# A change to a kernel

A Trainium2 kernel in raw Bass. Each change is traced through the code before it is run; then its result is given, and at the end why.

## The inputs

From the reference program:

~~~python
kernel_name = 'mk_adj_resnorm_d2_adj_r2_29b0ca'
~~~

The reference program's inputs, by name, type and shape:

~~~text
x: float32 [4096, 128]
adj: float32 [4096, 4096]
L0_gnn_W: float32 [128, 128]
L0_gnn_a: float32 [4, 64]
L1_gnn_x2: float32 [4096, 128]
L1_gnn_eps1: float32 [1]
L1_gnn_eps2: float32 [1]
L1_gnn_W1: float32 [3, 128, 128]
L1_gnn_b1: float32 [3, 128]
L1_gnn_W2: float32 [3, 128, 128]
L1_gnn_b2: float32 [3, 128]
L1_gnn_Wm: float32 [128, 256]
L1_gnn_bm: float32 [128]
~~~

## The kernel

This version passes the check below. Parts that the changes do not touch are left out, as marked.

~~~python
from contextlib import ExitStack
import concourse.bass as bass
from concourse import mybir
F32 = mybir.dt.float32
F16 = mybir.dt.float16
F8 = mybir.dt.float8e4
U8 = mybir.dt.uint8
I32 = mybir.dt.int32
ALU = mybir.AluOpType
ACT = mybir.ActivationFunctionType
X = mybir.AxisListType.X
RMAX = bass.bass_isa.ReduceOp.max
P = 128
Q = 32
NB = P // Q
K = 4
MASK_BYTE = 64.0
MASK_ONE = 2.0
STEP_GAIN = 2.0 ** 60
HP_TOP = 2.0 ** 15
Y_GAIN = 2.0 ** 10
RING = 4
PARTS = 3
ACT_STEPS = 10
ACT_FIRST = 9
EARLY = 2
SLOPE = 0.2
LN_EPS = 1e-5
def gat_gin_resnorm_kernel(nc, x, adj, w, a, x2, eps1, eps2, w1, b1, w2, b2, wm, bm, out):
    N, F = x.shape
    H, FH = a.shape[0], a.shape[1] // 2
    NT = N // P
    NC = NT // K
    CH = K * P
    JB = N // NB
    G = FH + 1
    HB = 4 * G
    AZ = H * HB
    AX = AZ + H * G
    ACC = AX + F
    BANK0 = 3 * HB
    L = w1.shape[0]
    with ExitStack() as ctx:
        def sb(name, shape, dt):
            return ctx.enter_context(nc.sbuf_tensor(name, shape, dt))
        def sem(name):
            return ctx.enter_context(nc.semaphore(name))
        KEPT = 2
        s_dram = nc.dram_tensor("s_rows", [H, N], F32).ap()
        mask_dram = nc.dram_tensor("mask_words", [NC - KEPT, P, NC * CH], I32).ap()
        x2s_dram = nc.dram_tensor("x2_sums", [NC, P, K * F], F32).ap()
        xs = sb("xs", [P, NT, F], F32)
        parts = sb("parts", [P, NT, 2, 2 * H * G + F], F16)
        rows = sb("rows", [P, 2, NB, JB], F32)
        mask = sb("mask", [P, 2, NB * JB], U8)
        maskT = sb("maskT", [P, 2, NC, CH], I32)
        ring = sb("ring", [P, RING, H, CH], I32)
        s_all = sb("s_all", [P, 2, H, CH], F32)
        sums = sb("sums", [P, K, ACC], F32)
        ident = sb("ident", [P, P], F32)
        wext = sb("wext", [P, F + 2 * H], F32)
        ds = sb("ds", [P, NT, 2 * H], F32)
        dneg = sb("dneg", [P, NT, H], F32)
        dbig = sb("dbig", [P, NT, H], F32)
        uw = sb("uw", [P, 2, NT, H], F32)
        top = sb("top", [P, H + 1], F32)
        topall = sb("topall", [P, H + 1], F32)
# ... lines 68 to 84 left out
        ps = ctx.enter_context(nc.psum_tensor("ps", [P, 8, 512], F32))
# ... lines 86 to 95 left out
            "p (t f) -> p t f", f=F)
        s_rows = s_all[:].rearrange("p r h i -> p (r h i)")[0:H, :]
        flat_sums = sums[:].rearrange("p t n -> p (t n)")
        w_a = flat_sums[:, 0:F].rearrange("p (h f) -> p h f", h=H)
        a_all = flat_sums[:, F:F + H * 2 * FH].rearrange("p (h f) -> p h f", h=H)
        vz = flat_sums[:, ACC * K - 2 * NT * H:ACC * K].rearrange("p (q t h) -> p q t h", q=2, h=H)
        vz_den = flat_sums[:, ACC * K - 4 * NT * H:ACC * K - 2 * NT * H].rearrange(
            "p (q t h) -> p q t h", q=2, h=H)
        own = F + H * 2 * FH
        part = [place.rearrange("p (t g) -> p t g", g=G) for place in (
            flat_sums[:, own:own + NT * G], flat_sums[:, own + NT * G:own + 2 * NT * G],
            flat_ring[:, H * CH:H * CH + NT * G])]
        ypart = rows[:, 0].rearrange("p b j -> p (b j)").bitcast(F16).rearrange(
            "p (c q k f) -> p c q k f", q=2, k=K, f=F)
        x2s = rows[:, 1].rearrange("p b j -> p (b j)")[:, 0:2 * K * F].rearrange(
            "p (r k f) -> p r k f", r=2, f=F)
        hid = s_all[:].rearrange("p r h i -> p (r h) i")
        res = flat_sums[:, 0:3 * K * F].rearrange("p (r k f) -> p r k f", r=3, f=F)
        ring8 = ring[:].rearrange("p r h i -> p (r h i)").bitcast(U8).rearrange(
            "p (r h i k) -> p r h i k", r=RING, h=H, k=K)
        ringf8 = ring[:].rearrange("p r h i -> p (r h i)").bitcast(F8).rearrange(
            "p (r h i k) -> p r h i k", r=RING, h=H, k=K)
        maskTf8 = maskT[:].rearrange("p r c i -> p (r c i)").bitcast(F8).rearrange(
            "p (r c i k) -> p r c i k", r=2, c=NC, k=K)
        x_v = x.rearrange("(b c w k) f -> b w c (k f)", b=NB, c=NC, w=Q)
        x2_v = x2.rearrange("(b c w k) f -> b w c (k f)", b=NB, c=NC, w=Q)
        out_v = out.rearrange("(b c w k) f -> c b w (k f)", b=NB, c=NC, w=Q)
        adj_v = adj.rearrange("(B c w k) (b j) -> c k b w B j", B=NB, c=NC, w=Q, b=NB)
        ring_v = [ring[:, 2 * r:2 * r + 2].rearrange("p r h i -> p (r h i)") for r in range(2)]
        ringTf8 = [ring_v[r].bitcast(F8).rearrange("p (c i k) -> p c i k", c=NC, k=K) for r in range(2)]
        gin_masks = [maskTf8[:, r] for r in range(2)] + ringTf8
        mask_v = [maskT[:, r].rearrange("p c i -> p (c i)") for r in range(2)]
        s_v = s_dram.rearrange("h (c i) -> c h i", i=CH)
        x_landed = sem("x_landed")
        w_landed = sem("w_landed")
        gin_w_landed = sem("gin_w_landed")
        x2_landed = sem("x2_landed")
        adj_landed = [sem(f"adj_landed{r}") for r in range(2)]
        s_stored = sem("s_stored")
        xw_top = sem("xw_top")
        s_landed = [sem(f"s_landed{r}") for r in range(2)]
        mask_stored = sem("mask_stored")
        x2s_stored = sem("x2s_stored")
        x2s_landed = [sem(f"x2s_landed{r}") for r in range(2)]
        ring_landed = sem("ring_landed")
        mask_landed = [sem(f"mask_landed{r}") for r in range(2)]
        out_stored = sem("out_stored")
        ident_zero = sem("ident_zero")
        ident_ready = sem("ident_ready")
        topall_ready = sem("topall_ready")
        wext_ready = sem("wext_ready")
        pe_pro = sem("pe_pro")
        act_pro = sem("act_pro")
        dve_pro = sem("dve_pro")
        chain = sem("chain")
        vz_ready = sem("vz_ready")
        uw_ready = sem("uw_ready")
        exp_ready = sem("exp_ready")
        vz_scaled = sem("vz_scaled")
        part_ready = sem("part_ready")
        den_cols = sem("den_cols")
        first_ready = sem("first_ready")
        second_ready = sem("second_ready")
        masked = sem("masked")
        turned = sem("turned")
        act_steps = sem("act_steps")
        dve_steps = sem("dve_steps")
        b_ready = sem("b_ready")
        b_used = sem("b_used")
        acc_done = sem("acc_done")
        act_evac = sem("act_evac")
        dve_evac = sem("dve_evac")
        g_chain = sem("g_chain")
        den_ready = sem("den_ready")
        rden_ready = sem("rden_ready")
        combined = sem("combined")
# ... lines 172 to 195 left out
        passed = sem("passed")
        def wait(eng, s, value):
            if not isinstance(value, int) or value > 0:
                eng.wait_ge(s, value)
        def wait_apart(eng, counts):
            for q, v in counts:
                wait(eng, q, v)
            eng.sem_inc(passed, 1)
        def attention_chunks(eng, chunk):
            chunk(0, 0)
            chunk(1, 1)
            with eng.Fori(0, (NC - 4) // 2) as i:
                chunk(i * 2 + 2, 0)
                chunk(i * 2 + 3, 1)
            chunk(NC - 2, 0)
            chunk(NC - 1, 1)
        def s_there(n, par):
            return s_landed[par], (n + (2 - par)) * 8
        def gin_chunks(eng, step):
            for p in range(KEPT):
                step(p, NC - KEPT + p, p)
            with eng.Fori(0, (NC - KEPT) // 2) as i:
                step(i * 2 + 2, i * 2, 0)
                step(i * 2 + 3, i * 2 + 1, 1)
# ... lines 220 to 223 left out
        def combine_sums(eng, n, tiles, settle):
# ... lines 225 to 231 left out
            for q in range(2):
                last = eng.tensor_tensor(
                    full[:, t0:t1, :, 2 * q, :], full[:, t0:t1, :, 2 * q, :],
                    uw[:, q, bass.ds(n * K + t0, t1 - t0), :].unsqueeze(3).to_broadcast(
                        [P, t1 - t0, H, G]), ALU.mult)
            settle(last)
            return eng.tensor_tensor(full[:, t0:t1, :, 0, :], full[:, t0:t1, :, 0, :],
                                     full[:, t0:t1, :, 2, :], ALU.add)
        def rows_of(buf, n, tiles):
            return buf[:, bass.ds(n * K + tiles[0], len(tiles)), :].rearrange("p t (h g) -> p t h g", h=H)
        def attention_output(eng, n, tiles):
            t0, t1 = tiles[0], tiles[-1] + 1
            return eng.tensor_tensor(g_out[:, t0:t1], full[:, t0:t1, :, 0, 0:FH],
                                     rden[:, t0:t1].unsqueeze(3).to_broadcast([P, t1 - t0, H, FH]), ALU.mult)
        steps = [(k, h) for k in range(K) for h in range(H)]
        def act_count(n, c):
            if not (isinstance(n, int) and n == 0):
                return ACT_STEPS
            return len(steps) if c == 0 else ACT_FIRST if c < NC - K else ACT_STEPS
        pool_tiles, dve_tiles = (0,), tuple(range(1, K))
        def operand(eng, j):
            h, q = j // 2, j % 2
            eng.tensor_copy(part[j % PARTS][:, :, FH], vz_den[:, q, :, h]).then_inc(den_cols, 1)
            eng.tensor_tensor(part[j % PARTS][:, :, 0:FH], xw[:, :, h * FH:(h + 1) * FH],
                              vz[:, q, :, h:h + 1].to_broadcast([P, NT, FH]),
                              ALU.mult).then_inc(part_ready, 1)
        block = ctx.enter_context(nc.Block())
        @block.sync
        def _(sp):
            sp.dma_start(wext[:, 0:F], w).then_inc(w_landed, 16)
            sp.dma_start(a_all, a.partition_broadcast(P)).then_inc(w_landed, 16)
            for b in range(NB):
                sp.dma_start(xs[b * Q:(b + 1) * Q, :, :].rearrange("p (c k) f -> p c (k f)", k=K),
                             x_v[b]).then_inc(x_landed, 16)
            def load_tile(c, t):
                for b in (0, 2, 1, 3):
                    sp.dma_start(rows[b * Q:(b + 1) * Q, t % 2, :, :],
                                 adj_v[c, t, b]).then_inc(adj_landed[t % 2], 16)
            def load_s(n, par):
                sp.dma_start(s_all[:, par, :, :], s_v[n].partition_broadcast(P)).then_inc(s_landed[par], 16)
            def store_x2_sums(n):
                sp.wait_ge(dve_evac, n * K + K)
                sp.dma_start(x2s_dram[n].rearrange("p (k f) -> p k f", k=K),
                             sums[:, :, AX:ACC]).then_inc(x2s_stored, 16)
            def load_chunk(n, par):
                early, last = (isinstance(n, int) and n == m for m in (1, NC - 1))
                for t in range(K):
                    if t == 2 and not last:
                        sp.wait_ge(turned, n * K)
                        sp.dma_start(mask_dram[n - 1], mask_v[1 - par]).then_inc(mask_stored, 16)
                    if t == 2 and not early:
                        sp.wait_ge(act_steps, (n - 1) * NC)
                        sp.wait_ge(dve_steps, (n - 1) * NC)
                        load_s(n, par)
                        store_x2_sums(n - 2)
                    sp.wait_ge(masked, n * K + t - 1)
                    load_tile(n, t)
            for b in range(NB):
                sp.dma_start(x2raw[b * Q:(b + 1) * Q, :, :].rearrange("p (c k) f -> p c (k f)", k=K),
                             x2_v[b]).then_inc(x2_landed, 16)
            load_tile(0, 0)
            load_tile(0, 1)
            for l in range(L):
                sp.dma_start(wraw[:, l, :], w1[l]).then_inc(gin_w_landed, 16)
                sp.dma_start(wraw[:, L + l, :], w2[l]).then_inc(gin_w_landed, 16)
            sp.dma_start(wraw[:, 2 * L:2 * L + 2, :],
                         wm.rearrange("o (q i) -> o q i", q=2)).then_inc(gin_w_landed, 16)
            with nc.allow_non_contiguous_dma("a bias per partition"):
                sp.dma_start(bias[:, 0:L], b1.rearrange("l f -> f l")).then_inc(gin_w_landed, 16)
                sp.dma_start(bias[:, L:2 * L], b2.rearrange("l f -> f l")).then_inc(gin_w_landed, 16)
            sp.dma_start(bm_all[:], bm.partition_broadcast(P)).then_inc(gin_w_landed, 16)
            sp.dma_start(eps_all[:, 0:1], eps1.partition_broadcast(P)).then_inc(gin_w_landed, 16)
            sp.dma_start(eps_all[:, 1:2], eps2.partition_broadcast(P)).then_inc(gin_w_landed, 16)
            sp.wait_ge(s_stored, 16)
            load_s(0, 0)
            for t in (2, 3):
                sp.wait_ge(masked, t - 1)
                load_tile(0, t)
            load_s(1, 1)
            load_chunk(1, 1)
            with sp.Fori(0, (NC - 4) // 2) as i:
                load_chunk(i * 2 + 2, 0)
                load_chunk(i * 2 + 3, 1)
            load_chunk(NC - 2, 0)
            load_chunk(NC - 1, 1)
            sp.wait_ge(masked, NC * K)
            def load_x2_sums(c, r):
                sp.dma_start(x2s[:, r].rearrange("p k f -> p (k f)"), x2s_dram[c]).then_inc(x2s_landed[r], 16)
            def store(p, c):
                sp.wait_ge(o_ready, p + 1)
                for b in range(NB):
                    sp.dma_start(out_v[c, b], res[b * Q:(b + 1) * Q, 2, :, :].rearrange("p k f -> p (k f)")
                                 ).then_inc(out_stored, 16)
            store_x2_sums(NC - 2)
            sp.wait_ge(x2s_stored, 16 * (NC - KEPT + 1))
            load_x2_sums(NC - KEPT, 0)
            sp.wait_ge(mask_stored, 16 * (NC - KEPT))
            sp.wait_ge(b_used, NC * NC)
            for r in range(2):
                sp.dma_start(ring_v[r], mask_dram[r]).then_inc(ring_landed, 16)
            store_x2_sums(NC - 1)
            sp.wait_ge(x2s_stored, 16 * NC)
            load_x2_sums(NC - 1, 1)
            for r in range(2):
                sp.wait_ge(gin_done, r + 1)
                load_x2_sums(r, r)
            store(0, NC - KEPT)
            sp.wait_ge(gin_done, 3)
            sp.dma_start(mask_v[0], mask_dram[2]).then_inc(mask_landed[0], 16)
            load_x2_sums(2, 0)
            store(1, NC - 1)
            sp.wait_ge(gin_done, 4)
            sp.dma_start(mask_v[1], mask_dram[3]).then_inc(mask_landed[1], 16)
            load_x2_sums(3, 1)
            store(2, 0)
            for p in (6, 7):
                sp.wait_ge(gin_done, p - 1)
                sp.dma_start(mask_v[p % 2], mask_dram[p - KEPT]).then_inc(mask_landed[p % 2], 16)
                load_x2_sums(p - KEPT, p % 2)
                store(p - 3, p - 3 - KEPT)
            with sp.Fori(5, NC) as p:
                store(p, p - KEPT)
            sp.wait_ge(out_stored, NC * 16 * NB)
        @block.gpsimd
        def _(pool):
            pool.memset(ident[:], 0.0).then_inc(ident_zero, 1)
            pool.wait_ge(ident_zero, 1)
            pool.affine_select(out=ident[:], in_=ident[:], compare_op=ALU.not_equal, fill=1.0, base=0,
                               pattern=[[-1, P]], channel_multiplier=1).then_inc(ident_ready, 1)
            pool.wait_ge(x2_top, 1)
            pool.partition_all_reduce(x2top[:, 1:2], x2top[:, 0:1], P, RMAX).then_inc(x2_topall, 1)
            pool.wait_ge(dve_pro, NC + 1)
            pool.partition_all_reduce(topall[:], top[:], P, RMAX).then_inc(topall_ready, 1)
            pool.wait_ge(vz_scaled, 1)
            pool.wait_ge(pe_pro, 3 * NC)
            for j in range(2 * H):
                wait(pool, second_ready, j + 1 - PARTS)
                operand(pool, j)
            def combine(n, tiles=tuple(range(K))):
                base = n * 5
                made = [0]
                def settle(ins):
                    ins.then_inc(g_chain, 1)
                    made[0] += 1
                    wait_apart(pool, [(g_chain, base + made[0])])
                pool.wait_ge(act_evac, n * K + K)
                pool.wait_ge(dve_evac, n * K + K)
                combine_sums(pool, n, tiles, settle).then_inc(den_ready, 1)
                pool.wait_ge(den_ready, n + 1)
                pool.wait_ge(rden_ready, n + 1)
                settle(attention_output(pool, n, tiles))
                t0, t1 = tiles[0], tiles[-1] + 1
                pool.tensor_scalar(neg[:, t0:t1], g_out[:, t0:t1], 0.0, None,
                                   ALU.min).then_inc(neg_ready, 1)
                settle(pool.tensor_scalar(g_out[:, t0:t1], g_out[:, t0:t1], 0.0, -1.0,
                                          ALU.max, ALU.add))
                pool.tensor_tensor(rows_of(xs, n, tiles), rows_of(xs, n, tiles), g_out[:, t0:t1],
                                   ALU.add).then_inc(x_added, 1)
                wait_apart(pool, [(x_added, n + 1), (elu_exp, n + 1)])
                pool.tensor_tensor(rows_of(xs, n, tiles), rows_of(xs, n, tiles), neg[:, t0:t1],
                                   ALU.add).then_inc(combined, 1)
            pool.wait_ge(uw_ready, 2)
            combine(0)
            combine(1)
            with pool.Fori(2, NC - 2) as n:
                combine(n)
            combine(NC - 2)
            combine(NC - 1, pool_tiles)
        @block.tensor
        def _(pe):
            pe.wait_ge(ident_ready, 1)
            pe.wait_ge(x_landed, 16 * NB)
            for g in range(NC):
                for k in range(K):
                    last = pe.transpose(ps[:, g, k * P:(k + 1) * P], xs[:, g * K + k, :], ident[:])
                last.then_inc(pe_pro, 1)
            pe.wait_ge(wext_ready, 1)
            for g in range(NC):
                pe.wait_ge(act_pro, g + 1)
                if g >= 4:
# ... lines 412 to 433 left out
            def add_x2(par, t, c, k, start, stop):
                for q in range(2):
                    mm = pe.matmul(ps[:, 2 * t + 1, HB + H * G:HB + H * G + F],
                                   maskTf8[:, par, c, t * P:(t + 1) * P, k], x2part[:, q, c * K + k, :],
                                   start=(start and q == 0), stop=stop, skip_group_check=True)
                return mm
            wait_apart(pe, [(x2_second, 1)])
            for t in range(K):
                wait_apart(pe, [(turned, t + 1)])
                for c in range(NC):
                    for k in range(K):
                        add_x2(0, t, c, k, c == 0 and k == 0, c == NC - 1 and k == K - 1)
            pe.wait_ge(second_ready, 2 * H)
            def attend(n, par):
                first = isinstance(n, int) and n == 0
                for c in range(NC):
                    m = n * NC + c
                    wait_apart(pe, [(b_ready, m + 1)])
                    for t in range(K):
# ... lines 453 to 455 left out
                        for k in range(K):
                            cols = slice(t * P, (t + 1) * P)
                            for h in range(H):
                                bank, at = (2 * t, h * HB) if h < 3 else (2 * t + 1, 0)
                                mm = pe.matmul(ps[:, bank, at:at + HB], ringf8[:, c % RING, h, cols, k],
                                               head_parts[:, c * K + k, h],
                                               start=(c == 0 and k == 0 and
                                                      (h == 0 or h == 3 and not first)),
                                               stop=(c == NC - 1 and k == K - 1), skip_group_check=True)
                            if t == K - 1 and k == K - 1:
                                mm.then_inc(b_used, 1)
                            done = c == NC - 1 and k == K - 1
                            width = H * G if first else H * G + F
                            for r in range(2):
                                mm = pe.matmul(ps[:, 2 * t + 1, HB:HB + width],
# ... lines 471 to 476 left out
            def layers(n):
                def layer(l):
                    for q in range(2):
                        pe.wait_ge(hid_ready, n * (2 * L + 2) + 2 * l + q + 1)
                        pe.matmul(ps[:, 4 + q, :], wt[:, q * L + l, :], hid[:, 2 * q + l % 2, :],
                                  start=True, stop=True).then_inc(mlp_done, 1)
                def merge():
                    pe.wait_ge(hid_ready, n * (2 * L + 2) + 2 * L + 2)
                    wait(pe, sum_ready, n)
                    for k in range(K):
                        for q in range(2):
                            mm = pe.matmul(ps[:, 6, k * F:(k + 1) * F],
                                           hid[:, 2 * q + L % 2, k * P:(k + 1) * P], wt[:, 2 * L + q, :],
                                           start=(k == 0 and q == 0), stop=(q == 1), skip_group_check=True)
                    mm.then_inc(merged, 1)
                return [lambda l=l: layer(l) for l in range(L)] + [merge]
            def add_neighbours(c, par, masks):
                for k in range(K):
                    for q in range(2):
                        pe.matmul(ps[:, 2 * par, :], ypart[:, c, q, k, :], masks[:, c, :, k],
                                  start=(c == 0 and k == 0 and q == 0),
                                  stop=(c == NC - 1 and k == K - 1 and q == 1))
            def turn_x2_sums(p, par):
                pe.wait_ge(x2s_landed[par], p * 8 + (16 - 8 * par))
                for k in range(K):
                    mm = pe.transpose(ps[:, 2 * par + 1, k * P:(k + 1) * P], x2s[:, par, k, :], ident[:])
                mm.then_inc(gin_done, 1)
            def gather(p, par, masks, landed, work, every):
                wait_apart(pe, [landed,
                                (hid_ready, p * (2 * L + 2) + (2 - 2 * (2 * L + 2)))])
                for c in range(NC):
                    add_neighbours(c, par, masks)
                    if work and c % every == every - 1:
                        work.pop(0)()
                turn_x2_sums(p, par)
# ... lines 512 to 529 left out
        def _(act):
# ... lines 531 to 555 left out
            def greater(n, par, c, k, h):
                return act.activation(ringf8[:, c % RING, h, :, k], s_all[:, par, h, :], ACT.Relu,
                                      bias=dbig[:, c * K + k, h:h + 1], scale=STEP_GAIN, saturate=False)
# ... lines 559 to 572 left out
            def elu_exponential(n):
                act.wait_ge(neg_ready, n + 1)
                act.activation(neg, neg, ACT.Exp).then_inc(elu_exp, 1)
            def evacuate(n):
                wait(act, combined, n)
                for t in range(K):
                    act.wait_ge(acc_done, n * K + (t + 1))
                    act.activation(sums[:, t, 0:BANK0], ps[:, 2 * t, 0:BANK0],
                                   ACT.Copy).then_inc(act_evac, 1)
            def compare(n, par):
                first, second, final = (isinstance(n, int) and n == m for m in (0, 1, NC - 1))
                for c in range(NC):
                    m = n * NC + c
                    if first and c == 1:
                        act.wait_ge(second_ready, 2 * H)
                    if first and c == 2:
                        act.wait_ge(x2_second, 1)
                    if c == 0 and not (isinstance(n, int) and n < 2):
                        elu_exponential(n - 2)
                    if c == (2 if second else 3) and not first:
                        evacuate(n - 1)
                    counts = [(b_used, m + (1 - RING))]
                    if c == 0:
                        counts.append(s_there(n, par))
                    wait_apart(act, counts)
                    begin = EARLY * (2 * H - 2) if first and c == 0 else 0
                    for k, h in steps[begin:act_count(n, c)]:
                        last = greater(n, par, c, k, h)
                    last.then_inc(act_steps, 1)
                if final:
                    elu_exponential(n - 1)
            attention_chunks(act, compare)
            def root(made):
                act.wait_ge(var_ready, made)
                t = (made - 1) * (NT - K)
                act.activation(std[:, t:t + (NT - K if made == 1 else K)],
                               var[:, t:t + (NT - K if made == 1 else K)], ACT.Sqrt).then_inc(std_ready, 1)
            def y_first_part(c):
                act.wait_ge(y_ready, c + 1)
                act.activation(ypart[:, c, 0], xs[:, c * K:(c + 1) * K, :], ACT.Copy,
                               scale=Y_GAIN).then_inc(y_first, 1)
            root(1)
# ... lines 615 to 621 left out
            def gin_layers(n, c, par):
                act.wait_ge(gin_done, n + 1)
                for q in range(2):
                    wait(act, merged, n)
                    act.activation(hid[:, 2 * q, :], ps[:, 2 * par + q, :], ACT.Copy,
                                   scale=gain[:, q:q + 1]).then_inc(hid_ready, 1)
# ... lines 628 to 637 left out
        def _(dve):
            links = [0]
            def link(ins):
                links[0] += 1
                ins.then_inc(chain, 1)
                dve.wait_ge(chain, links[0])
            dve.wait_ge(w_landed, 32)
            wv = wext[:, 0:F].rearrange("p (h f) -> p h f", h=H)
            for q, at in ((1, F), (0, F + H)):
                link(dve.tensor_tensor(w_a, wv, a_all[:, :, q * FH:(q + 1) * FH], ALU.mult))
                last = dve.tensor_reduce(wext[:, at:at + H], w_a, X, ALU.add)
                if q == 1:
                    link(last)
            last.then_inc(wext_ready, 1)
            dve.memset(ln_eps[:], LN_EPS)
            dve.wait_ge(x2_landed, 16 * NB)
            dve.tensor_reduce(x2top[:, 0:1], x2raw.rearrange("p t f -> p (t f)"), X, ALU.max,
                              apply_absolute_value=True).then_inc(x2_top, 1)
# ... lines 656 to 666 left out
            dve.wait_ge(xw_top, NC)
            dve.tensor_reduce(top[:, H:H + 1], top_xw[:], X, ALU.max)
            dve.tensor_reduce(top[:, 0:H], ds[:, :, 0:H].rearrange("p t h -> p h t"), X,
                              ALU.max).then_inc(dve_pro, 1)
            dve.wait_ge(x2_topall, 1)
            link(dve.tensor_scalar(x2top[:, 1:2], x2top[:, 1:2], 1e-30, None, ALU.max))
            dve.tensor_scalar(x2top[:, 4:5], x2top[:, 1:2], 1.0 / (HP_TOP * MASK_ONE), None, ALU.mult)
            link(dve.tensor_scalar(x2top[:, 3:4], x2top[:, 1:2], 1.0 / HP_TOP, None, ALU.mult))
            dve.reciprocal(x2top[:, 2:3], x2top[:, 3:4]).then_inc(x2_scale, 1)
            dve.tensor_scalar(dneg[:], ds[:, :, 0:H], -1.0, None, ALU.mult)
            link(dve.tensor_scalar(dbig[:], ds[:, :, 0:H], STEP_GAIN, None, ALU.mult))
            def turn(n, par, t):
                s = n * K + t
                dve.wait_ge(adj_landed[t % 2], (n * 2 + (t // 2 + 1)) * 16 * NB)
                wait(dve, turned, s - 1)
                dve.tensor_scalar(mask[:, t % 2, :], rows[:, t % 2, :, :].rearrange("p b j -> p (b j)"),
                                  0.0, MASK_BYTE, ALU.is_gt, ALU.mult).then_inc(masked, 1)
                dve.wait_ge(masked, s + 1)
                dve.transpose(
                    maskT[:, par, :, t * P:(t + 1) * P].rearrange("p c (b i) -> p b c i", b=NB),
                    mask[:, t % 2, :].bitcast(I32).rearrange("p (b c w) -> p b c w", b=NB, w=Q)
                ).then_inc(turned, 1)
            dve.wait_ge(topall_ready, 1)
            dall = topall[:, 0:H].unsqueeze(1).to_broadcast([P, NT, H])
            link(dve.tensor_tensor(ds[:, :, H:2 * H], ds[:, :, H:2 * H], dall, ALU.add))
            dve.tensor_tensor(ds[:, :, 0:H], ds[:, :, 0:H], dall, ALU.subtract).then_inc(exp_ready, 1)
            dve.tensor_scalar(uw[:, 0], ds[:, :, H:2 * H], 1.0 - SLOPE, 0.0, ALU.mult,
                              ALU.min).then_inc(exp_ready, 1)
            dve.tensor_scalar(uw[:, 1], ds[:, :, H:2 * H], 1.0 - SLOPE, 0.0, ALU.mult,
                              ALU.max).then_inc(exp_ready, 1)
            link(dve.tensor_scalar(topall[:, H:H + 1], topall[:, H:H + 1], 1e-30, None, ALU.max))
            link(dve.reciprocal(hscale[:], topall[:, H:H + 1]))
            turn(0, 0, 0)
            dve.wait_ge(vz_ready, 2)
            link(dve.tensor_scalar(vz_den, vz, HP_TOP, None, ALU.mult))
            dve.tensor_scalar(vz, vz_den, hscale[:, 0:1], None, ALU.mult).then_inc(vz_scaled, 1)
            turn(0, 0, 1)
            dve.wait_ge(x2_first, 1)
            dve.scalar_tensor_tensor(out=x2part[:, 1], in0=x2raw, scalar=x2top[:, 2:3], in1=x2part[:, 0],
                                     op0=ALU.mult, op1=ALU.subtract).then_inc(x2_second, 1)
            for j in range(2 * H):
                h, q = j // 2, j % 2
# ... lines 709 to 713 left out
            def evacuate(n):
                wait(dve, combined, n)
                wait(dve, x2s_stored, n * 16)
                for t in range(K):
                    dve.wait_ge(acc_done, n * K + (t + 1))
                    dve.tensor_copy(sums[:, t, BANK0:ACC], ps[:, 2 * t + 1, 0:ACC - BANK0]).then_inc(dve_evac, 1)
            def reciprocals(n, tiles=tuple(range(K)), made=0):
                t0, t1 = tiles[0], tiles[-1] + 1
                dve.tensor_scalar(rden[:, t0:t1], full[:, t0:t1, :, 0, FH], hscale[:, 0:1], None,
                                  ALU.mult).then_inc(den_scaled, 1)
                dve.wait_ge(den_scaled, n + (1 + made))
                return dve.reciprocal(rden[:, t0:t1], rden[:, t0:t1])
            def row_statistics(n):
                for k in range(K):
                    last = dve.bn_stats(stats[:, bass.ds(n * K + k, 1), :].rearrange("p a s -> p (a s)"),
                                        xs[:, bass.ds(n * K + k, 1), :].rearrange("p a f -> p (a f)"))
                return last
            def mask_group(n, par, c):
                m = n * NC + c
                dve.wait_ge(act_steps, m + 1)
                dve.wait_ge(dve_steps, m + 1)
                dve.tensor_tensor(ring[:, c % RING], ring[:, c % RING],
                                  maskT[:, par, c:c + 1, :].to_broadcast([P, H, CH]),
                                  ALU.bitwise_and).then_inc(b_ready, 1)
            def compare(n, par):
                first, second, final = (isinstance(n, int) and n == m for m in (0, 1, NC - 1))
                for c in range(NC):
                    m = n * NC + c
                    if first and c == 2:
                        dve.wait_ge(x2_second, 1)
                    if c == (2 if second else 3) and not first:
                        evacuate(n - 1)
                    wait(dve, b_used, m + (1 - RING))
                    if c == 0:
                        dve.wait_ge(*s_there(n, par))
                        dve.wait_ge(turned, n * K + K)
                    if first and c == 0:
                        dve.sem_inc(dve_steps, 1)
                    else:
                        for k, h in steps[act_count(n, c):]:
                            last = dve.tensor_scalar(
                                ring8[:, c % RING, h, :, k], s_all[:, par, h, :],
                                dneg[:, c * K + k, h:h + 1], MASK_BYTE, ALU.is_gt, ALU.mult)
                        last.then_inc(dve_steps, 1)
                    if c > 0:
                        mask_group(n, par, c - 1)
                    if c == 1 and not (isinstance(n, int) and n < 2):
                        dve.wait_ge(combined, n - 1)
                        row_statistics(n - 2).then_inc(stats_ready, 1)
                    if c == 6 and not first:
                        dve.wait_ge(den_ready, n)
                        reciprocals(n - 1).then_inc(rden_ready, 1)
                    if c >= NC - K and not final:
                        if c == NC - K:
                            wait(dve, acc_done, n * K)
                            wait(dve, mask_stored, n * 16)
                        turn(n + 1, 1 - par, c - (NC - K))
                mask_group(n, par, NC - 1)
                if final:
                    dve.wait_ge(combined, n)
                    row_statistics(n - 1).then_inc(stats_ready, 1)
            dve.wait_ge(second_ready, 2 * H)
            attention_chunks(dve, compare)
            def row_moments(t0, t1):
                mm, dd, vv = mean[:, t0:t1], spread[:, t0:t1], var[:, t0:t1]
                dve.tensor_tensor(mm, stats[:, t0:t1, 1], stats[:, t0:t1, 4], ALU.add)
                dve.tensor_tensor(dd, stats[:, t0:t1, 1], stats[:, t0:t1, 4], ALU.subtract)
                link(dve.tensor_tensor(vv, stats[:, t0:t1, 2], stats[:, t0:t1, 5], ALU.add))
                dve.tensor_scalar(mm, mm, 0.5, None, ALU.mult)
                dve.tensor_tensor(dd, dd, dd, ALU.mult)
                link(dve.tensor_scalar(vv, vv, 1.0 / F, LN_EPS, ALU.mult, ALU.add))
                dve.scalar_tensor_tensor(out=vv, in0=dd, scalar=0.25, in1=vv, op0=ALU.mult,
                                         op1=ALU.add).then_inc(var_ready, 1)
            def y_rows(c):
                for t in range(c * K, (c + 1) * K):
                    last = dve.tensor_scalar(xs[:, t, :], xs[:, t, :], mean[:, t:t + 1], rstd[:, t:t + 1],
                                             ALU.subtract, ALU.mult)
                last.then_inc(y_ready, 1)
            def y_rest(c):
                dve.wait_ge(y_first, c + 1)
                dve.scalar_tensor_tensor(out=ypart[:, c, 1], in0=xs[:, c * K:(c + 1) * K, :], scalar=Y_GAIN,
                                         in1=ypart[:, c, 0], op0=ALU.mult,
                                         op1=ALU.subtract).then_inc(y_second, 1)
            dve.wait_ge(stats_ready, NC - 1)
            row_moments(0, NT - K)
            dve.wait_ge(gin_w_landed, 16 * (2 * L + 6))
            dve.tensor_scalar(gain[:, 0:1], eps_all[:, 0:1], 2.0, 1.0 / (Y_GAIN * MASK_ONE), ALU.add, ALU.mult)
            dve.tensor_scalar(gain[:, 1:2], eps_all[:, 1:2], 2.0, x2top[:, 4:5], ALU.add, ALU.mult)
            dve.wait_ge(std_ready, 1)
            link(dve.reciprocal(rstd[:, 0:NT - K], std[:, 0:NT - K]))
# ... lines 804 to 817 left out
            dve.wait_ge(den_ready, NC)
            reciprocals(NC - 1, pool_tiles, 1).then_inc(rden_ready, 1)
            dve.tensor_scalar(neg[:, t0:t1], g_out[:, t0:t1], 0.0, None,
                              ALU.min).then_inc(neg_rest, 1)
# ... lines 822 to 838 left out
            def finish(n, c, par):
                cen, o = res[:, 0], res[:, 2]
                base = links[0]
                wait(dve, o_ready, n)
                dve.wait_ge(merged, n + 1)
                dve.tensor_tensor(cen, ps[:, 6, :].rearrange("p (k f) -> p k f", k=K),
# ... lines 845 to 855 left out
                dve.wait_ge(chain, n * 2 + (base + 2))
                wait(dve, out_stored, n * (16 * NB))
                for k in range(K):
                    last = dve.tensor_scalar(o[:, k, :], cen[:, k, :], moments[:, k, 0:1], rstd[:, k:k + 1],
                                             ALU.subtract, ALU.mult)
                last.then_inc(o_ready, 1)
            gin_chunks(dve, finish)
_INS = ['x', 'adj', 'L0_gnn_W', 'L0_gnn_a', 'L1_gnn_x2', 'L1_gnn_eps1', 'L1_gnn_eps2', 'L1_gnn_W1',
        'L1_gnn_b1', 'L1_gnn_W2', 'L1_gnn_b2', 'L1_gnn_Wm', 'L1_gnn_bm']
_OUTS = [((4096, 128), 'float32')]
def kernel(**inputs):
# ... lines 867 to 872 left out
    for name in _INS:
        a = _np.ascontiguousarray(inputs[name])
        arrays[f"in_{name}_dram"] = a
        args.append(nc.dram_tensor(f"in_{name}_dram", a.shape, _mybir.dt.from_np(a.dtype), kind="ExternalInput").ap())
    for i, (shape, dtype) in enumerate(_OUTS):
        dt = _mybir.dt.from_np(_np.dtype(dtype))
        args.append(nc.dram_tensor(f"out_{i}_dram", shape, dt, kind="ExternalOutput").ap())
# ... lines 880 to 884 left out
~~~

## The check

Each version is built for the chip and then run in the instruction-level simulator with its race detector on. The run must end, and the outputs must be finite and agree with the reference within bounds. A version can fail by a data race, a semaphore race, a deadlock, NaN or inf, wrong values, a read of memory that it has not written, or a refusal by the build. The simulator fills memory that was never written with NaN and refuses most reads of bytes that still belong to an earlier tile.

## Change 1, to the kernel above

~~~diff
--- before.py
+++ after.py
@@ -14,9 +14,9 @@
 Q = 32
 NB = P // Q
 K = 4
-MASK_BYTE = 64.0
-MASK_ONE = 2.0
-STEP_GAIN = 2.0 ** 60
+MASK_BYTE = 56.0
+MASK_ONE = 1.0
+STEP_GAIN = 2.0 ** 90
 HP_TOP = 2.0 ** 15
 Y_GAIN = 2.0 ** 10
 RING = 4
@@ -51,8 +51,7 @@
         x2s_dram = nc.dram_tensor("x2_sums", [NC, P, K * F], F32).ap()
         xs = sb("xs", [P, NT, F], F32)
         parts = sb("parts", [P, NT, 2, 2 * H * G + F], F16)
-        rows = sb("rows", [P, 2, NB, JB], F32)
-        mask = sb("mask", [P, 2, NB * JB], U8)
+        mask = sb("mask", [P, 2 * K, NB * JB], F8)
         maskT = sb("maskT", [P, 2, NC, CH], I32)
         ring = sb("ring", [P, RING, H, CH], I32)
         s_all = sb("s_all", [P, 2, H, CH], F32)
@@ -105,9 +104,9 @@
         part = [place.rearrange("p (t g) -> p t g", g=G) for place in (
             flat_sums[:, own:own + NT * G], flat_sums[:, own + NT * G:own + 2 * NT * G],
             flat_ring[:, H * CH:H * CH + NT * G])]
-        ypart = rows[:, 0].rearrange("p b j -> p (b j)").bitcast(F16).rearrange(
+        ypart = mask[:, 0:K, :].rearrange("p s j -> p (s j)").bitcast(F16).rearrange(
             "p (c q k f) -> p c q k f", q=2, k=K, f=F)
-        x2s = rows[:, 1].rearrange("p b j -> p (b j)")[:, 0:2 * K * F].rearrange(
+        x2s = mask[:, K:2 * K, :].rearrange("p s j -> p (s j)").bitcast(F32)[:, 0:2 * K * F].rearrange(
             "p (r k f) -> p r k f", r=2, f=F)
         hid = s_all[:].rearrange("p r h i -> p (r h) i")
         res = flat_sums[:, 0:3 * K * F].rearrange("p (r k f) -> p r k f", r=3, f=F)
@@ -130,7 +129,7 @@
         w_landed = sem("w_landed")
         gin_w_landed = sem("gin_w_landed")
         x2_landed = sem("x2_landed")
-        adj_landed = [sem(f"adj_landed{r}") for r in range(2)]
+        adj_landed = [sem(f"adj_landed{r}") for r in range(2 * K)]
         s_stored = sem("s_stored")
         xw_top = sem("xw_top")
         s_landed = [sem(f"s_landed{r}") for r in range(2)]
@@ -156,7 +155,6 @@
         den_cols = sem("den_cols")
         first_ready = sem("first_ready")
         second_ready = sem("second_ready")
-        masked = sem("masked")
         turned = sem("turned")
         act_steps = sem("act_steps")
         dve_steps = sem("dve_steps")
@@ -263,10 +261,6 @@
             for b in range(NB):
                 sp.dma_start(xs[b * Q:(b + 1) * Q, :, :].rearrange("p (c k) f -> p c (k f)", k=K),
                              x_v[b]).then_inc(x_landed, 16)
-            def load_tile(c, t):
-                for b in (0, 2, 1, 3):
-                    sp.dma_start(rows[b * Q:(b + 1) * Q, t % 2, :, :],
-                                 adj_v[c, t, b]).then_inc(adj_landed[t % 2], 16)
             def load_s(n, par):
                 sp.dma_start(s_all[:, par, :, :], s_v[n].partition_broadcast(P)).then_inc(s_landed[par], 16)
             def store_x2_sums(n):
@@ -275,22 +269,17 @@
                              sums[:, :, AX:ACC]).then_inc(x2s_stored, 16)
             def load_chunk(n, par):
                 early, last = (isinstance(n, int) and n == m for m in (1, NC - 1))
-                for t in range(K):
-                    if t == 2 and not last:
-                        sp.wait_ge(turned, n * K)
-                        sp.dma_start(mask_dram[n - 1], mask_v[1 - par]).then_inc(mask_stored, 16)
-                    if t == 2 and not early:
-                        sp.wait_ge(act_steps, (n - 1) * NC)
-                        sp.wait_ge(dve_steps, (n - 1) * NC)
-                        load_s(n, par)
-                        store_x2_sums(n - 2)
-                    sp.wait_ge(masked, n * K + t - 1)
-                    load_tile(n, t)
+                if not last:
+                    sp.wait_ge(turned, n * K)
+                    sp.dma_start(mask_dram[n - 1], mask_v[1 - par]).then_inc(mask_stored, 16)
+                if not early:
+                    sp.wait_ge(act_steps, (n - 1) * NC)
+                    sp.wait_ge(dve_steps, (n - 1) * NC)
+                    load_s(n, par)
+                    store_x2_sums(n - 2)
             for b in range(NB):
                 sp.dma_start(x2raw[b * Q:(b + 1) * Q, :, :].rearrange("p (c k) f -> p c (k f)", k=K),
                              x2_v[b]).then_inc(x2_landed, 16)
-            load_tile(0, 0)
-            load_tile(0, 1)
             for l in range(L):
                 sp.dma_start(wraw[:, l, :], w1[l]).then_inc(gin_w_landed, 16)
                 sp.dma_start(wraw[:, L + l, :], w2[l]).then_inc(gin_w_landed, 16)
@@ -304,9 +293,6 @@
             sp.dma_start(eps_all[:, 1:2], eps2.partition_broadcast(P)).then_inc(gin_w_landed, 16)
             sp.wait_ge(s_stored, 16)
             load_s(0, 0)
-            for t in (2, 3):
-                sp.wait_ge(masked, t - 1)
-                load_tile(0, t)
             load_s(1, 1)
             load_chunk(1, 1)
             with sp.Fori(0, (NC - 4) // 2) as i:
@@ -314,7 +300,7 @@
                 load_chunk(i * 2 + 3, 1)
             load_chunk(NC - 2, 0)
             load_chunk(NC - 1, 1)
-            sp.wait_ge(masked, NC * K)
+            sp.wait_ge(turned, NC * K)
             def load_x2_sums(c, r):
                 sp.dma_start(x2s[:, r].rearrange("p k f -> p (k f)"), x2s_dram[c]).then_inc(x2s_landed[r], 16)
             def store(p, c):
@@ -358,6 +344,15 @@
             pool.wait_ge(ident_zero, 1)
             pool.affine_select(out=ident[:], in_=ident[:], compare_op=ALU.not_equal, fill=1.0, base=0,
                                pattern=[[-1, P]], channel_multiplier=1).then_inc(ident_ready, 1)
+            def load_chunk(n):
+                for t in range(K):
+                    if n >= 2:
+                        pool.wait_ge(turned, (n - 2) * K + t + 1)
+                    for b in (0, 2, 1, 3):
+                        pool.dma_start(mask[b * Q:(b + 1) * Q, n % 2 * K + t, :].rearrange(
+                            "w (b j) -> w b j", b=NB), adj_v[n, t, b]).then_inc(adj_landed[n % 2 * K + t], 16)
+            pool.wait_ge(x_landed, 16 * NB)
+            load_chunk(0)
             pool.wait_ge(x2_top, 1)
             pool.partition_all_reduce(x2top[:, 1:2], x2top[:, 0:1], P, RMAX).then_inc(x2_topall, 1)
             pool.wait_ge(dve_pro, NC + 1)
@@ -390,13 +385,13 @@
                 wait_apart(pool, [(x_added, n + 1), (elu_exp, n + 1)])
                 pool.tensor_tensor(rows_of(xs, n, tiles), rows_of(xs, n, tiles), neg[:, t0:t1],
                                    ALU.add).then_inc(combined, 1)
+            load_chunk(1)
+            load_chunk(2)
             pool.wait_ge(uw_ready, 2)
-            combine(0)
-            combine(1)
-            with pool.Fori(2, NC - 2) as n:
-                combine(n)
-            combine(NC - 2)
-            combine(NC - 1, pool_tiles)
+            for n in range(NC):
+                if n + 3 < NC:
+                    load_chunk(n + 3)
+                combine(n, tuple(range(K)) if n < NC - 1 else pool_tiles)
         @block.tensor
         def _(pe):
             pe.wait_ge(ident_ready, 1)
@@ -676,15 +671,10 @@
             dve.tensor_scalar(dneg[:], ds[:, :, 0:H], -1.0, None, ALU.mult)
             link(dve.tensor_scalar(dbig[:], ds[:, :, 0:H], STEP_GAIN, None, ALU.mult))
             def turn(n, par, t):
-                s = n * K + t
-                dve.wait_ge(adj_landed[t % 2], (n * 2 + (t // 2 + 1)) * 16 * NB)
-                wait(dve, turned, s - 1)
-                dve.tensor_scalar(mask[:, t % 2, :], rows[:, t % 2, :, :].rearrange("p b j -> p (b j)"),
-                                  0.0, MASK_BYTE, ALU.is_gt, ALU.mult).then_inc(masked, 1)
-                dve.wait_ge(masked, s + 1)
+                dve.wait_ge(adj_landed[par * K + t], n * (8 * NB) + (16 - 8 * par) * NB)
                 dve.transpose(
                     maskT[:, par, :, t * P:(t + 1) * P].rearrange("p c (b i) -> p b c i", b=NB),
-                    mask[:, t % 2, :].bitcast(I32).rearrange("p (b c w) -> p b c w", b=NB, w=Q)
+                    mask[:, par * K + t, :].bitcast(I32).rearrange("p (b c w) -> p b c w", b=NB, w=Q)
                 ).then_inc(turned, 1)
             dve.wait_ge(topall_ready, 1)
             dall = topall[:, 0:H].unsqueeze(1).to_broadcast([P, NT, H])
~~~

### Trace

1. Hunks in order.
- Constants: `MASK_BYTE` 56, `MASK_ONE` 1.0, `STEP_GAIN` 2^90.
- `rows` goes; `mask` becomes F8 with 8 slots of 4096 bytes.
- `ypart` and `x2s` become views of `mask`.
- `adj_landed` grows from 2 semaphores to 8; `masked` goes.
- SP loses `load_tile`; its `load_chunk` keeps the mask store, `load_s` and the x2 store.
- The wait before the GIN loads becomes `turned, NC * K`.
- Pool gains `load_chunk(n)`, issuing adj DMAs into `mask`.
- Pool's combine loop is unrolled, with loads three chunks ahead.
- `turn` drops its `tensor_scalar` and waits on one of 8 semaphores.

2. Shapes. The output has N=4096 rows and F=128, so NT=32, NC=8 and JB=1024; `maskT` and the slot arithmetic agree. Before, `rows` took 32768 bytes and `mask` 8192; now `mask` takes 32768, so space falls by 8192.
`ypart` needs 8·2·4·128=8192 F16 elements, or 16384 bytes, exactly slots 0..3. `x2s` takes 1024 F32 elements, the 4096 bytes of slot 4 alone. Both fit.

3. Do the mask bytes still mean one? Byte 56 is 0x38, which is 1.0 in a format with bias 7 and three mantissa bits. DVE writes 56 or 0 into `ring8`, and `bitwise_and` with 0x38 gives 1.0 or 0. ACT writes an overflowed Relu with `saturate=False`: the infinity pattern 0x78 or the all-ones pattern 0x7F, AND 0x38, is 0x38 in both cases.
A finite value would be dangerous: 0x48 AND 0x38 is 0x08. That needs a positive difference below about 240·2^-90, near 2^-82. `scale=STEP_GAIN` and `dbig` use the same power of two, and the Trainium skill's ScalarE page describes one fused multiply-add with one rounding, so unequal ordinary scores give far more. Products near 2^95 stay below the fp32 limit. This closes.

4. Is the factor carried through? In attention, numerator and denominator are both scaled by the mask byte, and `rden` divides them. In GIN, `gain[:, 0:1]` has `1.0 / (Y_GAIN * MASK_ONE)` and `x2top[:, 4:5]` has `1.0 / (HP_TOP * MASK_ONE)`; both follow the new constant.

5. Does the cast give the mask? `mask` is F8 while adj was loaded into F32 `rows` by SP. The cast is issued from Pool, where the Trainium skill's DMA page allows it. An entry 1.0 becomes 0x38, and 0.0 becomes 0. The old `is_gt` threshold is gone, so another positive value would now go wrong. The old code used the thresholded mask in GIN sums too (`add_neighbours`), consistent with a binary adjacency matrix. The input generator is not printed, so some risk remains.

6. DMA geometry. The destination `mask[b*Q:(b+1)*Q, slot, :]` viewed as `w b j` is [32,4,1024]; source `adj_v[n,t,b]` is [32,4,1024]. Partitions come from dim 0 alone. `mask[:, par*K+t, :].bitcast(I32)` has 1024 words, splitting into 4·8·32 as before. All 128 partitions are written by the four DMAs.

7. Counts on `adj_landed[par*K+t]`. Each load adds 4·16=64. The wait is n·32+(16−8·par)·4: n=0 gives 64; n=1 gives 32+32=64; n=2 gives 128; n=3 gives 96+32=128; n=6 gives 256; n=7 gives 224+32=256. These are exactly all loads so far.
Can a later load fill an earlier count? Load n waits `turned >= (n-2)*K+t+1`, and that transpose followed its own adj wait. Only one group is in flight per semaphore. The same wait protects the slot's bytes against overwrite.

8. Does Pool deadlock? `load_chunk(0)` needs only `x_landed`. `load_chunk(2)` waits `turned` 1..4; all of chunk 0 must be turned before SP or PE can progress, and its remaining turn calls lie in the left-out prologue lines. They need data already issued.
At n=0, `load_chunk(3)` waits 5..8, chunk 1's turns, made in compare(0), c=4..7. Those use chunk 1 and need no combine. `combine(0)` then supplies `den_ready` for compare(1), c=6. It finishes after `elu_exponential(0)` in ACT compare(2), c=0; reaching that needs turn(2), already loaded.
Chunk 3 was also issued, so turn(3) in compare(2) has its data. `load_chunk(4)` follows `combine(0)`, its `turned` 9..12 were reached in compare(1), and turn(4) comes in compare(3).

9. Last trips: n=4 issues chunk 7, waiting `turned` 21..24, chunk 5's turns in compare(4). It follows `combine(3)`, which ends after compare(5) starts. Turn(7) is in compare(6). No cycle. For n=7, `pool_tiles` is passed as before, and `base = n * 5` works for Python integers.

10. SP without its tile waits. `load_chunk(1)` waits `turned` 4 and stores `mask_v[0]`. `load_chunk(2)` waits `turned` 8, then both step counts 8, so `s_all[:,0]` is finished with before reload. `store_x2_sums(0)` waits `dve_evac` 4, made in compare(1) without needing that store. At n=5, steps 32 release `s_all[:,1]` of chunk 3, and `dve_evac` 16 comes from compare(4).
Did `masked` order anything more? The old mask store was preceded by `masked >= n*K`, already implied by `turned >= n*K`. Hence the possible overlap of adjacent `mask_stored` stores is no wider than before.

11. `load_s(1, 1)` moves ahead of two `masked` waits. `s_rows` covers both halves of `s_all`, and the preceding `s_stored` wait covers the whole store. `load_s(0, 0)` already overwrote one half under that wait. `hid` also views `s_all`, but it is used only later, in the GIN layers; any other alias of the second half would be in left-out lines.

12. DVE `turn` loses `wait(dve, turned, s - 1)`. That wait guarded reuse of two mask slots by the removed write. Four transposes now read different slots and write disjoint `t*P` ranges. Overwriting `maskT[:, par]` still follows `acc_done` and `mask_stored` at `c == NC - K`.

13. Overlays. SP waits `turned` 32 before loading `x2s` into slot 4, so turn(7) has finished. ACT writes `ypart` only after `y_ready`, and DVE issued that increment after all turns; slots 0..3 were last loaded for chunk 6, whose arrival `turn` awaited. No load of `mask` remains afterwards.

14. Every visible count and reuse closes. The riskiest new access is the casting DMA into a reused `mask` slot, closed by `pool.wait_ge(turned, (n - 2) * K + t + 1)`. The remaining doubt is non-binary adjacency or an unseen alias. The forecast is a pass.

Verdict before the run: it passes the check (chance of passing: 82 in 100).

### Result

The version failed with a semaphore race.

~~~text
SemaphoreRace: DVE (I-7752) waits for semaphore $116 mask_stored >= 16, which can be met by SP (I-78) (incremented it to 16) and also by SP (I-97) (incremented it to 32): on hardware the wait may pass after either.
~~~

## Trying a fix

DVE's `wait(dve, mask_stored, n * 16)` is the wait for 16 in `compare(1)`, meant for the `mask_dram[0]` store (I-78). The next store (I-97, to 32) needs only `turned` 8, reached in `compare(0)`, before that wait. Nothing orders its increments after the wait or after the first store's completion. Before the change, SP issued chunk 1's tiles 2 and 3 behind the first store, and `turned` 8 needed both landed; their completions on the same engines likely ordered the stores. Moving those loads to Pool cut this link, which step 10 overlooked. Each store can be made to follow its predecessor's completion. An SP wait before the store supplies this for every chunk; holding the store until DVE's wait would need another signal. The `s_landed` and `x2s_stored` increments remain ordered by the step and `dve_evac` waits.

~~~diff
--- before.py
+++ after.py
@@ -272,4 +272,5 @@
                 if not last:
                     sp.wait_ge(turned, n * K)
+                    wait(sp, mask_stored, (n - 1) * 16)
                     sp.dma_start(mask_dram[n - 1], mask_v[1 - par]).then_inc(mask_stored, 16)
                 if not early:
~~~

For n=1 the helper emits no wait; for n=2 to 6 it waits for 16 to 80, exactly the stores already issued. Each uncounted increment then follows the counted ones. A store waits only on an earlier DMA, so no cycle appears. The new risk is small: one more register-held count in SP's loop. A second race that this one hid, or an alias in left-out lines, remains the main doubt; a pass is likely. Chance of passing: 84 in 100.

The patched version passed the check.

The pass confirms that ordering the stores clears the race, though the patched version was not run on a chip. The patch cures the fault and keeps Pool's loads; it gives up overlap of consecutive mask stores and can hold SP's later `load_s`. "would need another signal" is false: `turned` at `n * K + 1` follows DVE's wait. "waits only on an earlier DMA" omits `turned`; SP's loop gains two waits.

## Why change 1 failed

The rule: an increment that a wait did not count is safe when ordered after that wait or after the increments it counted. The Trainium skill's DMA page gives the basis: completion increments of two DMAs in flight can together meet the count.

What protected the passing kernel was likely the strongly ordered semaphore write on that page, which lands after its engine's earlier writes. Store and load each divide over 16 engines, so awaiting the load's full count also covered the store. That the checker credits this link is inferred from its verdicts. A chip could be harmed: `turn(2)` may overwrite `maskT[:, 0]` while its store still reads it (not run).

The trace in hindsight. Step 10 went wrong: "Hence the possible overlap of adjacent `mask_stored` stores is no wider than before." It compared only the thresholds `masked >= n*K` and `turned >= n*K`, and missed what the moved loads had proved by landing. Both halves of the move are printed in the change. The step even admitted a possible overlap and closed it by comparison with the old code. Running DVE's wait `n * 16` with n=1 against SP's first two stores would have shown the ambiguity.

Step 12 then relied on `mask_stored` to protect `maskT[:, par]`, which it no longer did, and step 14's "Every visible count and reuse closes" inherits the error. Step 7 asked the right question, whether a later DMA can fill an earlier count, but only of `adj_landed`. The patched version answers it for `mask_stored` by making each store await the full count of the stores before it.

To carry over. When DMA loads move to another queue, list every earlier DMA on the old queue whose completion was proved by awaiting those loads. For each semaphore such DMAs share, check whether a second one can be issued before the first is proved complete and before the wait for the intermediate count has passed.
